# A change to a kernel

A Trainium2 kernel in Tile for eight cores. Each change is traced through the code before it is run; then its result is given, and at the end why.

## The inputs

From the reference program:

~~~python
kernel_name = 'mk_conv_preact_d2_conv_nhwc768_r4_ce2305'
~~~

The reference program's inputs, by name, type and shape, before any split over the cores:

~~~text
x: bfloat16 [64, 14, 14, 192]
L0_conv_qkv_w: bfloat16 [576, 192]
L0_conv_qkv_b: bfloat16 [576]
L0_conv_rel_pos_h: bfloat16 [27, 16]
L0_conv_rel_pos_w: bfloat16 [27, 16]
L0_conv_proj_w: bfloat16 [192, 192]
L0_conv_proj_b: bfloat16 [192]
L1_conv_qkv_w: bfloat16 [192, 576]
L1_conv_qkv_b: bfloat16 [576]
L1_conv_proj_w: bfloat16 [192, 192]
L1_conv_proj_b: bfloat16 [192]
L1_conv_rel_pos_h: bfloat16 [63, 16]
L1_conv_rel_pos_w: bfloat16 [63, 16]
~~~

## The kernel

This version passes the check below.

~~~python
from contextlib import ExitStack
import ml_dtypes
import numpy as np
import concourse.bass as bass
from concourse import mybir
BF = mybir.dt.bfloat16
F32 = mybir.dt.float32
ALU = mybir.AluOpType
ACTF = mybir.ActivationFunctionType
C = 192
T = 196
NIMG = 8
WIN = 76.0
LMIN = 1e-30
GRP = 4
XE = 316
TILE_HEADS = [(0,), (0, 1), (1,), (1, 2), (2,)]
TILE_BLOCK = [0, 1, 3, 4, 6]
TILE_TOK = [0, 128, 60, 188, 120]
def input_shard_spec():
    return {"x": (("core_a", "core_b", "hbm"), None, None, None)}
def const_tables():
    b = np.zeros((128, 128 + 84 + 1024 + 640), np.float32)
    b[:, 0:128] = np.eye(128)
    s78 = b[:, 128:212].reshape(128, 6, 14)
    sel = b[:, 212:1236].reshape(128, 4, 256)
    oh = b[:, 1236:1876]
    for j in range(6):
        for k in range(13):
            s78[13 * j + k, j, k] = 1.0
    for tri in range(4):
        sel[3 * tri + 2, tri, 8:8 + T] = -1.0
    t = np.arange(T)
    for j in range(3):
        for k in range(13):
            oh[48 + 13 * j + k, j * T:(j + 1) * T] = t // 14 == 13 - k
            oh[87 + 13 * j + k, j * T:(j + 1) * T] = t % 14 == 13 - k
    oh[126, 0:T] = -1.0
    oh[127, T:2 * T] = -1.0
    f = np.zeros((128, 96 + 6 + 6 + 7), np.float32)
    p = np.arange(128)
    f[:96, 0:96] = p[:96, None] // 6 == p[None, :96] // 6
    f[:96, 96:102] = p[:96, None] // 16 == np.arange(6)[None]
    f[:, 102:108] = 0.25 * f[:, 96:102]
    for blk, (lo, hi) in enumerate(((0, 128), (0, 68), (68, 128), (0, 128), (0, 8), (8, 128), (0, 76))):
        f[lo:hi, 108 + blk] = 1.0
    return b.astype(ml_dtypes.bfloat16), f
def fview(ap, off, dims):
    return bass.AP(ap.tensor, ap.offset + off, [list(ap.ap[0])] + [list(d) for d in dims])
def kernel(tc, ins, outs):
    nc = tc.nc
    with ExitStack() as st:
        _kernel(tc, nc, st, ins, outs)
def _kernel(tc, nc, st, ins, outs):
    V, S, P, PE, SP = nc.vector, nc.scalar, nc.gpsimd, nc.tensor, nc.sync
    cpool = st.enter_context(tc.sbuf_pool(name="const", bufs=1))
    ptpool = st.enter_context(tc.sbuf_pool(name="pt", bufs=2))
    wpool = st.enter_context(tc.sbuf_pool(name="work", bufs=2))
    ps_s = st.enter_context(tc.psum_pool(name="ps_s", bufs=4))
    ps_o = st.enter_context(tc.psum_pool(name="ps_o", bufs=1))
    ps_m = st.enter_context(tc.psum_pool(name="ps_m", bufs=3))
    def ct(shape, dt, name):
        return cpool.tile(shape, dt, name=name)
    x, out = ins["x"], outs[0]
    tb, tf = const_tables()
    dcb = nc.inline_tensor(tb.view(np.uint8), name="tb").bitcast(BF)
    dcf = nc.inline_tensor(tf.view(np.uint8), name="tf").bitcast(F32)
    cb = ct([128, 1236], BF, "cb")
    cf = ct([128, 115], F32, "cf")
    oh = ct([128, 640], BF, "oh")
    ident = cb[:, 0:128]
    S78 = cb[0:78, 128:212]
    sel = cb[:, 212:1236].rearrange("p (a b) -> p a b", a=4)
    G, m6, m6q, m7 = cf[0:96, 0:96], cf[0:96, 96:102], cf[0:96, 102:108], cf[:, 108:115]
    Kp = [ct([128, 2, 2, GRP, 640], BF, f"Kp{g}") for g in range(2)]
    xall = ct([98, NIMG, 2, C], BF, "xall")
    xin = [xall[:, i] for i in range(NIMG)]
    ylast = ct([98, 2 * C + 2], BF, "ylast")
    V.memset(ylast[:, 2 * C:], 0.0)
    xv = x.rearrange("b h w c -> b (h w) c").rearrange("b (p k) c -> b p k c", k=2)
    w0q = ct([96, 6, C], BF, "w0q")
    w0p = ct([96, 2, C], BF, "w0p")
    wS = [ct([97, 2, 3 * C], BF, f"wS{l}") for l in range(2)]
    wP = [ct([97, 2, C], BF, f"wP{l}") for l in range(2)]
    rp = ct([27, 4, 16], BF, "rp")
    xg = x.rearrange("b h w c -> b (h w) c").rearrange("b (p k) c -> p b (k c)", k=2)
    xa = xall[:].rearrange("p b k c -> p b (k c)")
    S.dma_start(out=cb[:, 0:212], in_=dcb[:, 0:212])
    SP.dma_start(out=xa[:, 0:2], in_=xg[:, 0:2])
    S.dma_start(out=xa[:, 2:GRP], in_=xg[:, 2:GRP])
    SP.dma_start(out=w0q[:], in_=ins["L0_conv_qkv_w"].rearrange("(a p) c -> p a c", p=96))
    S.dma_start(out=cf[:], in_=dcf[:])
    for k, nm in enumerate(("h", "w")):
        for l in range(2):
            (SP, S)[k].dma_start(out=rp[:, 2 * l + k, :], in_=ins[f"L{l}_conv_rel_pos_{nm}"][0:27, :])
    S.dma_start(out=oh[:], in_=dcb[:, 1236:1876])
    SP.dma_start(out=wS[0][96:97, 0, :], in_=ins["L0_conv_qkv_b"][:].unsqueeze(0))
    SP.dma_start(out=cb[:, 212:1236], in_=dcb[:, 212:1236])
    S.dma_start(out=w0p[:], in_=ins["L0_conv_proj_w"].rearrange("(a p) c -> p a c", p=96))
    S.dma_start(out=wP[0][96:97, 0, :], in_=ins["L0_conv_proj_b"][:].unsqueeze(0))
    def late_loads():
        SP.dma_start(out=xa[:, GRP:], in_=xg[:, GRP:])
        SP.dma_start(out=wS[1][0:96], in_=ins["L1_conv_qkv_w"].rearrange("(a p) c -> p a c", p=96))
        SP.dma_start(out=wP[1][0:96], in_=ins["L1_conv_proj_w"].rearrange("(a p) c -> p a c", p=96))
        P.dma_start(out=wS[1][96:97, 0, :], in_=ins["L1_conv_qkv_b"][:].unsqueeze(0))
        P.dma_start(out=wP[1][96:97, 0, :], in_=ins["L1_conv_proj_b"][:].unsqueeze(0))
        SP.dma_start(out=Kp[1][:].rearrange("p a b c d -> p (a b c) d"),
                     in_=oh[:].unsqueeze(1).to_broadcast([128, 16, 640]))
    mhalf = ct([96, 8], F32, "mhalf")
    V.memset(mhalf[:], -0.5)
    ones = ct([128, 98], BF, "ones")
    V.memset(ones[:], 1.0)
    nset = 2
    xh = [[ct([97, 2, XE], BF, f"xh{g}_{i}") for i in range(GRP)] for g in range(nset)]
    Tq = ct([96, 2, GRP, T], BF, "Tq")
    Tk = ct([96, 2, GRP, T], BF, "Tk")
    aTq = ct([96, 2, GRP, T], BF, "aTq")
    relS = ct([78, 2, 2, GRP, T], BF, "relS")
    cB = [ct([96, 2, 6, 14], BF, f"cB{n}") for n in range(GRP)]
    lm = ct([128, 2 * NIMG], F32, "lm")
    Qp = [ct([128, 4, GRP, T], BF, f"Qp{g}") for g in range(nset)]
    Vp = [[ct([128, 7, 4, 17], BF, f"Vp{g}_{i}") for i in range(GRP)] for g in range(nset)]
    OT = [ct([97, 2, T], BF, f"OT{i}") for i in range(2)]
    xT = [[ct([96, 2, T], BF, f"xT{l}_{i}") for i in range(NIMG)] for l in range(2)]
    MT = [ct([128, T], BF, f"MT{i}") for i in range(4)]
    Mb = [ct([128, 2, 128], BF, f"M{i}") for i in range(2)]
    for i in range(GRP):
        P.memset(xh[0][i][96:97, 0, :], 1.0)
    def presets():
        for g in range(nset):
            for i in range(GRP):
                if g:
                    P.memset(xh[g][i][96:97, 0, :], 1.0)
                P.tensor_copy(out=Vp[g][i][:, :, :, 16], in_=m7.unsqueeze(2).to_broadcast([128, 7, 4]))
            P.memset(Mb[g][:], 0.0)
            P.memset(OT[g][96:97, 0, :], 1.0)
    def preset_k():
        for i in range(GRP):
            (S.copy if i < 2 else P.tensor_copy)(out=Kp[0][:, i // 2, i % 2], in_=oh[:].unsqueeze(1).to_broadcast([128, 4, 640]))
    W6 = [[ct([96, 14, 78], BF, f"W6_{l}{k}") for k in range(2)] for l in range(2)]
    def weights0():
        for ci in range(2):
            pw = ps_m.tile([96, 576], BF, name="pw", tag="m")
            for a in range(6):
                PE.transpose(pw[:, a * 96:(a + 1) * 96], w0q[:, a, ci * 96:(ci + 1) * 96], ident[0:96, 0:96])
            V.tensor_copy(out=wS[0][0:96, ci, :], in_=pw[:])
        pw = ps_m.tile([96, 2, C], BF, name="pwp", tag="m")
        for ci in range(2):
            for a in range(2):
                PE.transpose(pw[:, ci, a * 96:(a + 1) * 96], w0p[:, a, ci * 96:(ci + 1) * 96], ident[0:96, 0:96])
        V.tensor_copy(out=wP[0][0:96], in_=pw[:])
    def relweights():
        rep = ct([27, 4, 6, 16], BF, "rep")
        V.tensor_copy(out=rep[:], in_=rp[:].unsqueeze(2).to_broadcast([27, 4, 6, 16]))
        pr = ps_m.tile([96, 4, 28], BF, name="pr", tag="m")
        for k in range(4):
            PE.transpose(pr[:, k, 0:27], rep[:, k].rearrange("p a b -> p (a b)"), ident[0:27, 0:27])
        R = ct([96, 4, 28], F32, "R")
        V.tensor_copy(out=R[:, :, 0:27], in_=pr[:, :, 0:27])
        D = ct([96, 4, 14, 13], F32, "D")
        for k in range(4):
            V.tensor_tensor(out=D[:, k], in0=fview(R[:, k], 0, [[1, 14], [1, 13]]),
                            in1=fview(R[:, k], 13, [[1, 14], [0, 13]]), op=ALU.subtract)
        for l in range(2):
            if l == 1:
                yield
            for k in range(2):
                eng = V if (l == 0 and k == 0) else P
                d = D[:, 2 * l + k]
                for a in range(0, 14, 7):
                    eng.tensor_tensor(
                        out=fview(W6[l][k][:], a * 78, [[78, 7], [13, 6], [1, 13]]),
                        in0=fview(d, a * 13, [[13, 7], [0, 6], [1, 13]]),
                        in1=fview(m6, 0, [[0, 7], [1, 6], [0, 13]]), op=ALU.mult)
    def prep_a(l, i):
        if l == 0:
            pt = ps_m.tile([96, 2, T], BF, name="pxt", tag="m")
            for k in range(2):
                for ci in range(2):
                    PE.transpose(pt[:, ci, k * 98:(k + 1) * 98], xin[i][:, k, ci * 96:(ci + 1) * 96],
                                 ident[0:98, 0:98])
            (S.copy if i in (1, 3) else V.tensor_copy)(out=fview(xT[0][i][:], 0, [[T, 2], [1, 2], [2, 98]]),
                          in_=pt[:].rearrange("p a (k t) -> p a k t", k=2))
    def prep_b(l, stt):
        sv = stt[:].rearrange("p a b s -> p (a b) s")
        me, v0, mo, v1 = (sv[:, :, q] for q in (1, 2, 4, 5))
        w = wpool.tile([96, 8, 8], F32, name="gnw")
        rr = wpool.tile([96, 2, 8], F32, name="gnr")
        V.tensor_add(out=rr[:, 0, :], in0=me, in1=mo)
        V.tensor_add(out=w[:, 0, :], in0=v0, in1=v1)
        V.tensor_mul(out=w[:, 1, :], in0=me, in1=me)
        V.tensor_mul(out=w[:, 2, :], in0=mo, in1=mo)
        V.tensor_add(out=w[:, 1, :], in0=w[:, 1, :], in1=w[:, 2, :])
        V.tensor_scalar(out=w[:, 1, :], in0=w[:, 1, :], scalar1=98.0, scalar2=None, op0=ALU.mult)
        V.tensor_add(out=rr[:, 1, :], in0=w[:, 0, :], in1=w[:, 1, :])
        return rr, w
    def prep_b2(rr, w):
        pg = ps_m.tile([96, 16], F32, name="pg", tag="m")
        PE.matmul(pg[:], G, rr[:].rearrange("p a b -> p (a b)"), start=True, stop=True)
        gs = wpool.tile([96, 2, 8], F32, name="gns")
        V.tensor_copy(out=gs[:].rearrange("p a b -> p (a b)"), in_=pg[:])
        mr = wpool.tile([96, 2, 8], F32, name="gmr")
        V.tensor_scalar(out=mr[:, 0, :], in0=gs[:, 0, :], scalar1=1.0 / 12.0, scalar2=None, op0=ALU.mult)
        V.tensor_scalar(out=w[:, 3, :], in0=gs[:, 1, :], scalar1=1.0 / 1176.0, scalar2=1e-5,
                        op0=ALU.mult, op1=ALU.add)
        V.tensor_mul(out=w[:, 4, :], in0=mr[:, 0, :], in1=mr[:, 0, :])
        V.tensor_sub(out=w[:, 5, :], in0=w[:, 3, :], in1=w[:, 4, :])
        P.tensor_tensor(out=mr[:, 1, :], in0=w[:, 5, :], in1=mhalf[:], op=ALU.pow)
        return mr
    def prep_c(l, g, n, i, mr, eng):
        h = xh[g][n]
        for ci in range(2):
            s = 2 * n + ci
            eng.tensor_scalar(out=h[0:96, ci, 0:T], in0=xT[l][i][:, ci, :], scalar1=mr[:, 0, s:s + 1],
                              scalar2=mr[:, 1, s:s + 1], op0=ALU.subtract, op1=ALU.mult)
        eng.tensor_copy(out=h[0:97, 0, T:XE], in_=h[0:97, 0, 0:XE - T])
        eng.tensor_copy(out=h[0:96, 1, T:XE], in_=h[0:96, 1, 0:XE - T])
    def prep_qk(l, g, n, exact):
        for w in range(2):
            p = ps_m.tile([96, 2, T], F32, name="pqk", tag="m")
            for u in range(2):
                for ci in range(2):
                    kk = 97 if ci == 0 else 96
                    c0 = (2 * w + u) * 96
                    PE.matmul(p[:, u], wS[l][0:kk, ci, c0:c0 + 96], xh[g][n][0:kk, ci, 0:T],
                              start=ci == 0, stop=ci == 1)
            if w == 0:
                S.copy(out=Tq[:, :, n, :], in_=p[:])
            else:
                S.activation(out=Tk[:, :, n, :], in_=p[:], func=ACTF.Copy, scale=0.25)
                if not exact:
                    kc = wpool.tile([96, 2, 14], F32, name="kc")
                    V.tensor_reduce(out=kc[:], in_=fview(p[:], 0, [[T, 2], [1, 14], [14, 14]]),
                                    axis=mybir.AxisListType.X, op=ALU.max, apply_absolute_value=True)
                    P.tensor_tensor(out=cB[n][:], in0=kc[:].unsqueeze(2).to_broadcast([96, 2, 6, 14]),
                                    in1=fview(m6q, 0, [[0, 2], [1, 6], [0, 14]]), op=ALU.mult)
            yield
        if not exact:
            V.tensor_single_scalar(out=aTq[:, :, n, :].bitcast(mybir.dt.uint16), in_=Tq[:, :, n, :].bitcast(mybir.dt.uint16),
                                   scalar=0x7FFF, op=ALU.bitwise_and)
    def prep_rel(l, g):
        for u in range(2):
            for k in range(2):
                for hf in range(2):
                    p = ps_m.tile([78, 7, GRP, 14], F32, name="prl", tag="m")
                    for a in range(7):
                        pos = hf * 7 + a
                        src = Tq[:, u]
                        if k == 0:
                            rhs = fview(src, pos * 14, [[T, GRP], [1, 14]])
                        else:
                            rhs = fview(src, pos, [[T, GRP], [14, 14]])
                        PE.matmul(p[:, a], W6[l][k][:, pos, :], rhs, start=True, stop=True)
                    dst = relS[:, k, u]
                    if k == 0:
                        o = fview(dst, hf * 98, [[14, 7], [T, GRP], [1, 14]])
                    else:
                        o = fview(dst, hf * 7, [[1, 7], [T, GRP], [14, 14]])
                    (S.copy if hf else V.tensor_copy)(out=o, in_=p[:])
                    yield
    def prep_dma(g):
        for v in range(2):
            SP.dma_start(out=Qp[g][0:48, v::2], in_=Tq[48 * v:48 * v + 48])
            for j in range(3):
                r = 48 * v + 16 * j
                (SP if j < 2 else P).dma_start(
                    out=Kp[g][16 * j:16 * j + 16, v, :, :, j * T:(j + 1) * T].rearrange("p a b c -> p (a b) c"),
                    in_=Tk[r:r + 16].rearrange("p a b c -> p (a b) c"))
    def prep_dma_rel(g):
        for k in range(2):
            for v in range(2):
                SP.dma_start(out=Qp[g][48 + 39 * k:87 + 39 * k, v::2], in_=relS[39 * v:39 * v + 39, k])
    mcnt = [0]
    mtof = {}
    def shift_rows(l, g, n, i, M, floor):
        pm = ps_m.tile([128, T], BF, name="pm", tag="m")
        PE.transpose(pm[:, T - 128:T], M[:, 1, :], ident)
        PE.transpose(pm[:, 0:128], M[:, 0, :], ident)
        mt = MT[mcnt[0] % 4]
        mcnt[0] += 1
        if floor:
            V.tensor_scalar(out=mt[:], in0=pm[:], scalar1=0.0, scalar2=None, op0=ALU.max)
        else:
            V.tensor_copy(out=mt[:], in_=pm[:])
        P.dma_start(out=Qp[g][126:127, :, n, :], in_=mt[0:12:3, :])
        P.dma_start(out=Qp[g][127:128, :, n, :], in_=mt[1:12:3, :])
        mtof[(l, i)] = mt
    def boundsteps(l, g, n, i):
        M = Mb[mcnt[0] % 2]
        red = wpool.tile([128, 2, 2, 2, 6], F32, name="red")
        for qc in range(2):
            q0 = 0 if qc == 0 else T - 128
            p = ps_m.tile([128, 2, 2, 6, 14], F32, name="pu", tag="m")
            for u in range(2):
                PE.matmul(p[:, 0, u], aTq[:, u, n, q0:q0 + 128], cB[n][:, u], start=True, stop=False,
                          skip_group_check=True)
                PE.matmul(p[:, 0, u], relS[:, 1, u, n, q0:q0 + 128], S78, start=False, stop=True,
                          skip_group_check=True)
                PE.matmul(p[:, 1, u], relS[:, 0, u, n, q0:q0 + 128], S78, start=True, stop=True,
                          skip_group_check=True)
            V.tensor_reduce(out=red[:, qc], in_=p[:], axis=mybir.AxisListType.X, op=ALU.max)
            yield
        V.scalar_tensor_tensor(out=fview(M[:], 0, [[128, 2], [1, 12]]),
                               in0=red[:, :, 0].rearrange("p a u h -> p a (u h)"), scalar=-WIN,
                               in1=red[:, :, 1].rearrange("p a u h -> p a (u h)"), op0=ALU.add, op1=ALU.add)
        yield
        yield
        yield
        shift_rows(l, g, n, i, M, True)
        yield
    def maxsteps(l, g, n, i):
        M = Mb[mcnt[0] % 2]
        for qc in range(2):
            q0 = 0 if qc == 0 else T - 128
            for pr in range(6):
                s = ps_s.tile([128, 2, T], F32, name="mx", tag="s")
                if pr < 4:
                    PE.matmul(s[:], Qp[g][0:126, pr, n, q0:q0 + 128], Kp[g][0:126, pr % 2, pr // 2, n, 0:2 * T],
                              start=True, stop=True)
                    o = M[:, qc, 3 * pr:3 * pr + 2]
                else:
                    for e in range(2):
                        tri = 2 * (pr - 4) + e
                        PE.matmul(s[:, e, :], Qp[g][0:126, tri, n, q0:q0 + 128],
                                  Kp[g][0:126, tri % 2, tri // 2, n, 2 * T:3 * T], start=True, stop=True)
                    o = fview(M[:, qc], 6 * (pr - 4) + 2, [[3, 2]])
                V.tensor_reduce(out=o, in_=s[:], axis=mybir.AxisListType.X, op=ALU.max)
                yield
        shift_rows(l, g, n, i, M, False)
        yield
    def prep_v(l, g, n):
        p = ps_m.tile([128, 7, 4, 16], F32, name="pv", tag="m")
        for t in range(5):
            hs = TILE_HEADS[t]
            b = TILE_BLOCK[t]
            for ci in range(2):
                kk = 97 if ci == 0 else 96
                w = wS[l][0:kk, ci, :]
                rhs = fview(w, 2 * C + 16 * hs[0], [[16, len(hs)], [48, 4], [1, 16]])
                PE.matmul(p[:, b:b + len(hs)], xh[g][n][0:kk, ci, TILE_TOK[t]:TILE_TOK[t] + 128], rhs,
                          start=ci == 0, stop=ci == 1)
        V.tensor_tensor(out=Vp[g][n][:, :, :, 0:16], in0=p[:],
                        in1=m7.unsqueeze(2).unsqueeze(3).to_broadcast([128, 7, 4, 16]), op=ALU.mult)
    pend = []
    now = [0]
    def at(delay, fn):
        pend.append((now[0] + delay, len(pend), fn))
    def tick():
        now[0] += 1
        while True:
            due = [e for e in pend if e[0] <= now[0]]
            if not due:
                return
            e = min(due, key=lambda e: e[0])
            pend.remove(e)
            e[2]()
    def flush():
        while pend:
            tick()
    def attn(l, g, n, i, each=None, exact=False, done=None):
        mt = mtof[(l, i)]
        PT = ptpool.tile([128, 20, T], BF, name="PT")
        box = {}
        def pv(tri):
            if tri == 0:
                box["o"] = ps_o.tile([128, 2, 4, 51], F32, name="po", tag="o")
            o = box["o"]
            for qc in range(2):
                q0 = 0 if qc == 0 else T - 128
                for tt in range(5):
                    hs = TILE_HEADS[tt]
                    b = TILE_BLOCK[tt]
                    PE.matmul(o[:, qc, tri, hs[0] * 17:(hs[-1] + 1) * 17], PT[:, 5 * tri + tt, q0:q0 + 128],
                              Vp[g][n][:, b:b + len(hs), tri, :], start=tt == 0, stop=tt == 4,
                              skip_group_check=True)
            if tri == 3:
                norm()
                at(4, transp)
        def norm():
            ov = box["o"][:].rearrange("p a b (c d) -> p (a b c) d", d=17)
            rec = wpool.tile([128, 24], F32, name="rec")
            on = wpool.tile([128, 2, C], BF, name="on")
            box["on"] = on
            if exact:
                V.reciprocal(out=rec[:], in_=ov[:, :, 16])
            else:
                k = l * NIMG + i
                lc = wpool.tile([128, 24], F32, name="lc")
                V.tensor_scalar(out=lc[:], in0=ov[:, :, 16], scalar1=LMIN, scalar2=None, op0=ALU.max)
                V.reciprocal(out=rec[:], in_=lc[:])
            V.tensor_tensor(out=on[:].rearrange("p a (c d) -> p (a c) d", d=16), in0=ov[:, :, 0:16],
                            in1=rec[:].unsqueeze(2).to_broadcast([128, 24, 16]), op=ALU.mult)
            if not exact:
                V.tensor_reduce(out=lm[:, k:k + 1], in_=lc[:], axis=mybir.AxisListType.X, op=ALU.min)
                if k == 2 * NIMG - 1:
                    flag()
        def transp():
            on = box["on"]
            pt = ps_m.tile([96, 2, T], BF, name="pot", tag="m")
            for ci in range(2):
                PE.transpose(pt[:, ci, T - 128:T], on[:, 1, ci * 96:(ci + 1) * 96], ident)
                PE.transpose(pt[:, ci, 0:128], on[:, 0, ci * 96:(ci + 1) * 96], ident)
            V.tensor_copy(out=OT[i % 2][0:96], in_=pt[:])
            at(2, proj)
        def proj():
            ot = OT[i % 2]
            if l == 0:
                p = ps_m.tile([96, 2, T], F32, name="pp", tag="m")
                for co in range(2):
                    for ci in range(2):
                        kk = 97 if ci == 0 else 96
                        PE.matmul(p[:, co, :], wP[l][0:kk, ci, co * 96:(co + 1) * 96], ot[0:kk, ci, :],
                                  start=ci == 0, stop=ci == 1)
                V.tensor_tensor(out=xT[1][i][:], in0=p[:], in1=xT[0][i][:], op=ALU.add)
            else:
                p = ps_m.tile([98, 2, C], F32, name="pf", tag="m")
                for k in range(2):
                    for ci in range(2):
                        kk = 97 if ci == 0 else 96
                        PE.matmul(p[:, k, :], ot[0:kk, ci, k::2], wP[l][0:kk, ci, :],
                                  start=ci == 0, stop=False, skip_group_check=True)
                    for ci in range(2):
                        PE.matmul(p[:, k, ci * 96:(ci + 1) * 96], xT[1][i][:, ci, k::2],
                                  ident[0:96, 0:96], start=False, stop=ci == 1, skip_group_check=True)
                if i == NIMG - 1:
                    V.tensor_copy(out=ylast[:, 0:2 * C], in_=p[:].rearrange("p k c -> p (k c)"))
                else:
                    V.tensor_copy(out=xin[i], in_=p[:])
            if done is not None:
                done(i)
        for b in range(10):
            s = ps_s.tile([128, 2, T], F32, name="sc", tag="s")
            for q in range(2):
                t = 2 * b + q
                tri, tt = divmod(t, 5)
                PE.matmul(s[:, q, :], Kp[g][:, tri % 2, tri // 2, n, tt * 128:(tt + 1) * 128], Qp[g][:, tri, n, :],
                          start=True, stop=tt < 3, skip_group_check=True)
                if tt >= 3:
                    PE.matmul(s[:, q, :], sel[:, tri, (tt - 3) * 128:(tt - 2) * 128], mt[:],
                              start=False, stop=True, skip_group_check=True)
            S.activation(out=PT[:, 2 * b:2 * b + 2, :], in_=s[:], func=ACTF.Exp)
            if b in (2, 4, 7, 9):
                at(3, lambda tri=(2, 4, 7, 9).index(b): pv(tri))
            tick()
            if each is not None:
                each(b)
    def prep(l, g, grp, exact=False):
        lead = l == 0 and g == 0 and not exact
        stt = wpool.tile([96, GRP, 2, 6], F32, name="stt")
        for n, i in enumerate(grp):
            if l == 1 and n == GRP - 1:
                for _ in range(7):
                    yield
            if l == 0 and not exact:
                prep_a(l, i)
            for ci in range(2):
                V.bn_stats(out=stt[:, n, ci, :], in_=xT[l][i][:, ci, :])
            yield
        rr, w = prep_b(l, stt)
        for _ in range(0 if lead else 3):
            yield
        mr = prep_b2(rr, w)
        for _ in range(1 if lead else 4):
            yield
        for n, i in enumerate(grp):
            prep_c(l, g, n, i, mr, V)
            if n % 2:
                yield
        for n, i in enumerate(grp):
            for _ in prep_qk(l, g, n, exact):
                pass
            if lead:
                warm(1)
            yield
        prep_dma(g)
        for q, _ in enumerate(prep_rel(l, g)):
            if lead:
                warm(1)
            if q % 2:
                yield
        prep_dma_rel(g)
        if exact:
            for n, i in enumerate(grp):
                prep_v(l, g, n)
            return
        bs = [boundsteps(l, g, n, grp[n]) for n in range(2)]
        for f in bs:
            next(f)
            next(f)
            if lead:
                prep_v(l, g, bs.index(f))
            yield
        if not lead:
            for n in range(GRP):
                prep_v(l, g, n)
                if n % 2:
                    yield
        for f in bs:
            drain(f)
            yield
        if lead:
            for n in range(2, GRP):
                prep_v(l, g, n)
    def drain(gen):
        if gen is not None:
            for _ in gen:
                pass
    A, B = list(range(GRP)), list(range(GRP, NIMG))
    every = ct([98, NIMG - 1, 8, 2 * C], BF, "every")
    elast = ct([98, 8, 2 * C + 2], BF, "elast")
    ov = out.rearrange("b h w c -> b (h w) c").rearrange("(r b) (p k) c -> b p r (k c)", r=8, k=2)
    ALL8 = [list(range(8))]
    def send(cc, i):
        if i < NIMG - 1:
            cc.remote_dma_broadcast_einops(every[:, i], xin[i].rearrange("p k c -> p (k c)"),
                                           remote_sem=cc.sems[i], repeat="R p f -> S p R f")
        else:
            cc.remote_dma_broadcast_einops(elast[:], ylast[:], remote_sem=cc.sems[i], repeat="R p f -> S p R f")
    def store(cc, i):
        if i < NIMG - 1:
            cc.wait_inc(cc.sems[i], 16, acquire=[every[:, i]])
            SP.dma_start(out=ov[i], in_=every[:, i])
        else:
            cc.wait_inc(cc.sems[i], 16, acquire=[elast[:]])
            SP.dma_start(out=ov[i], in_=elast[:, :, 0:2 * C])
    def stage(l, g, grp, side, cc=None):
        def done(i):
            if cc is not None:
                send(cc, i)
                if i > 0:
                    store(cc, i - 1)
        for n, i in enumerate(grp):
            nxt = boundsteps(l, g, n + 2, grp[n + 2]) if n + 2 < GRP else None
            def each(b):
                if side is not None:
                    next(side, None)
                if nxt is not None:
                    next(nxt, None)
            attn(l, g, n, i, each, done=done)
            drain(nxt)
        drain(side)
    def flag():
        f = wpool.tile([128, 2], F32, name="f")
        V.tensor_reduce(out=f[:, 0:1], in_=lm[:], axis=mybir.AxisListType.X, op=ALU.min)
        fb = wpool.tile([128, 1], BF, name="fb")
        V.tensor_scalar(out=fb[:], in0=f[:, 0:1], scalar1=LMIN, scalar2=None, op0=ALU.is_le)
        pf = ps_m.tile([98, 1], F32, name="pfl", tag="m")
        PE.matmul(pf[:], ones[:], fb[:], start=True, stop=True)
        V.tensor_copy(out=ylast[:, 2 * C:2 * C + 1], in_=pf[:])
    wz = ct([128, 2, T], BF, "wz")
    V.memset(wz[:], 0.0)
    def warm(n):
        for _ in range(n):
            s = ps_s.tile([128, 2, T], F32, name="wm", tag="s")
            PE.matmul(s[:], wz[:, 0, 0:128], wz[:], start=True, stop=True)
    order = tc.manual_schedule(engines={mybir.EngineType.PE})
    order.__enter__()
    pre = prep(0, 0, A)
    warm(8)
    for _ in range(4):
        next(pre)
    warm(14)
    next(pre)
    rw = relweights()
    weights0()
    next(rw)
    presets()
    preset_k()
    warm(10)
    drain(pre)
    late_loads()
    drain(rw)
    stage(0, 0, A, prep(0, 1, B))
    stage(0, 1, B, prep(1, 0, A))
    with tc.collective(replica_groups=ALL8, shared_outs=[every[:], elast[:]], sems=NIMG) as cc:
        stage(1, 0, A, prep(1, 1, B), cc)
        stage(1, 1, B, None, cc)
        flush()
        order.__exit__(None, None, None)
        store(cc, NIMG - 1)
    fs = ct([1, 1], F32, "fs")
    V.tensor_reduce(out=fs[:], in_=elast[0:1, :, 2 * C], axis=mybir.AxisListType.X, op=ALU.add)
    fi = ct([1, 1], mybir.dt.int32, "fi")
    V.tensor_copy(out=fi[:], in_=fs[:])
    redo = nc.values_load(fi[0:1, 0:1], min_val=0, max_val=1024)
    with tc.If(redo > 0):
        for l in range(2):
            for g, grp in enumerate((A, B)):
                drain(prep(l, g, grp, True))
                for n, i in enumerate(grp):
                    drain(maxsteps(l, g, n, i))
                    attn(l, g, n, i, None, True)
                    flush()
        with tc.collective(replica_groups=ALL8, shared_outs=[every[:], elast[:]], sems=NIMG) as cc:
            for i in range(NIMG):
                send(cc, i)
            for i in range(NIMG):
                store(cc, i)
~~~

## The check

Each version is built for the chip and then run in the instruction-level simulator with its race detector on. The run must end, and the outputs must be finite and agree with the reference within bounds. A version can fail by a data race, a semaphore race, a deadlock, NaN or inf, wrong values, a read of memory that it has not written, or a refusal by the build. The simulator fills memory that was never written with NaN and refuses most reads of bytes that still belong to an earlier tile. Tile gives a tile its slot at its first write; tiles of one tag take their slots in the order in which the code first writes them, while other ready work may be reordered; a deadlock over slots is found when the kernel is built.

## Change 1, to the kernel above

~~~diff
--- before.py
+++ after.py
@@ -20,28 +20,26 @@
 def input_shard_spec():
     return {"x": (("core_a", "core_b", "hbm"), None, None, None)}
 def const_tables():
-    b = np.zeros((128, 128 + 84 + 1024 + 640), np.float32)
+    b = np.zeros((128, 128 + 84 + 640), np.float32)
     b[:, 0:128] = np.eye(128)
     s78 = b[:, 128:212].reshape(128, 6, 14)
-    sel = b[:, 212:1236].reshape(128, 4, 256)
-    oh = b[:, 1236:1876]
+    oh = b[:, 212:852]
     for j in range(6):
         for k in range(13):
-            s78[13 * j + k, j, k] = 1.0
-    for tri in range(4):
-        sel[3 * tri + 2, tri, 8:8 + T] = -1.0
+            s78[13 * j + k, j, k] = 1.0 + 2.0 ** -7
     t = np.arange(T)
     for j in range(3):
         for k in range(13):
             oh[48 + 13 * j + k, j * T:(j + 1) * T] = t // 14 == 13 - k
             oh[87 + 13 * j + k, j * T:(j + 1) * T] = t % 14 == 13 - k
     oh[126, 0:T] = -1.0
+    oh[126, 2 * T:3 * T] = -1.0
     oh[127, T:2 * T] = -1.0
     f = np.zeros((128, 96 + 6 + 6 + 7), np.float32)
     p = np.arange(128)
     f[:96, 0:96] = p[:96, None] // 6 == p[None, :96] // 6
     f[:96, 96:102] = p[:96, None] // 16 == np.arange(6)[None]
-    f[:, 102:108] = 0.25 * f[:, 96:102]
+    f[:, 102:108] = 0.25 * (1.0 + 2.0 ** -7) * f[:, 96:102]
     for blk, (lo, hi) in enumerate(((0, 128), (0, 68), (68, 128), (0, 128), (0, 8), (8, 128), (0, 76))):
         f[lo:hi, 108 + blk] = 1.0
     return b.astype(ml_dtypes.bfloat16), f
@@ -65,12 +63,11 @@
     tb, tf = const_tables()
     dcb = nc.inline_tensor(tb.view(np.uint8), name="tb").bitcast(BF)
     dcf = nc.inline_tensor(tf.view(np.uint8), name="tf").bitcast(F32)
-    cb = ct([128, 1236], BF, "cb")
+    cb = ct([128, 212], BF, "cb")
     cf = ct([128, 115], F32, "cf")
     oh = ct([128, 640], BF, "oh")
     ident = cb[:, 0:128]
     S78 = cb[0:78, 128:212]
-    sel = cb[:, 212:1236].rearrange("p (a b) -> p a b", a=4)
     G, m6, m6q, m7 = cf[0:96, 0:96], cf[0:96, 96:102], cf[0:96, 102:108], cf[:, 108:115]
     Kp = [ct([128, 2, 2, GRP, 640], BF, f"Kp{g}") for g in range(2)]
     xall = ct([98, NIMG, 2, C], BF, "xall")
@@ -78,8 +75,9 @@
     ylast = ct([98, 2 * C + 2], BF, "ylast")
     V.memset(ylast[:, 2 * C:], 0.0)
     xv = x.rearrange("b h w c -> b (h w) c").rearrange("b (p k) c -> b p k c", k=2)
-    w0q = ct([96, 6, C], BF, "w0q")
-    w0p = ct([96, 2, C], BF, "w0p")
+    scratch = Kp[1][0:96, 0, 0].rearrange("p a b -> p (a b)")
+    w0q = scratch[:, 0:6 * C].rearrange("p (a b) -> p a b", a=6)
+    w0p = scratch[:, 6 * C:8 * C].rearrange("p (a b) -> p a b", a=2)
     wS = [ct([97, 2, 3 * C], BF, f"wS{l}") for l in range(2)]
     wP = [ct([97, 2, C], BF, f"wP{l}") for l in range(2)]
     rp = ct([27, 4, 16], BF, "rp")
@@ -88,15 +86,14 @@
     S.dma_start(out=cb[:, 0:212], in_=dcb[:, 0:212])
     SP.dma_start(out=xa[:, 0:2], in_=xg[:, 0:2])
     S.dma_start(out=xa[:, 2:GRP], in_=xg[:, 2:GRP])
-    SP.dma_start(out=w0q[:], in_=ins["L0_conv_qkv_w"].rearrange("(a p) c -> p a c", p=96))
+    SP.dma_start(out=w0q, in_=ins["L0_conv_qkv_w"].rearrange("(a p) c -> p a c", p=96))
     S.dma_start(out=cf[:], in_=dcf[:])
     for k, nm in enumerate(("h", "w")):
         for l in range(2):
             (SP, S)[k].dma_start(out=rp[:, 2 * l + k, :], in_=ins[f"L{l}_conv_rel_pos_{nm}"][0:27, :])
-    S.dma_start(out=oh[:], in_=dcb[:, 1236:1876])
+    S.dma_start(out=oh[:], in_=dcb[:, 212:852])
     SP.dma_start(out=wS[0][96:97, 0, :], in_=ins["L0_conv_qkv_b"][:].unsqueeze(0))
-    SP.dma_start(out=cb[:, 212:1236], in_=dcb[:, 212:1236])
-    S.dma_start(out=w0p[:], in_=ins["L0_conv_proj_w"].rearrange("(a p) c -> p a c", p=96))
+    S.dma_start(out=w0p, in_=ins["L0_conv_proj_w"].rearrange("(a p) c -> p a c", p=96))
     S.dma_start(out=wP[0][96:97, 0, :], in_=ins["L0_conv_proj_b"][:].unsqueeze(0))
     def late_loads():
         SP.dma_start(out=xa[:, GRP:], in_=xg[:, GRP:])
@@ -119,10 +116,11 @@
     cB = [ct([96, 2, 6, 14], BF, f"cB{n}") for n in range(GRP)]
     lm = ct([128, 2 * NIMG], F32, "lm")
     Qp = [ct([128, 4, GRP, T], BF, f"Qp{g}") for g in range(nset)]
+    Qc = [ct([128, 4, GRP, T], BF, f"Qc{g}") for g in range(nset)]
     Vp = [[ct([128, 7, 4, 17], BF, f"Vp{g}_{i}") for i in range(GRP)] for g in range(nset)]
     OT = [ct([97, 2, T], BF, f"OT{i}") for i in range(2)]
-    xT = [[ct([96, 2, T], BF, f"xT{l}_{i}") for i in range(NIMG)] for l in range(2)]
-    MT = [ct([128, T], BF, f"MT{i}") for i in range(4)]
+    xT = [[ct([96, 2, T], BF, f"xT_{i}") for i in range(NIMG)]] * 2
+    MT = [ct([12, T], BF, f"MT{i}") for i in range(4)]
     Mb = [ct([128, 2, 128], BF, f"M{i}") for i in range(2)]
     for i in range(GRP):
         P.memset(xh[0][i][96:97, 0, :], 1.0)
@@ -157,7 +155,7 @@
             PE.transpose(pr[:, k, 0:27], rep[:, k].rearrange("p a b -> p (a b)"), ident[0:27, 0:27])
         R = ct([96, 4, 28], F32, "R")
         V.tensor_copy(out=R[:, :, 0:27], in_=pr[:, :, 0:27])
-        D = ct([96, 4, 14, 13], F32, "D")
+        D = ct([96, 4, 14, 13], BF, "D")
         for k in range(4):
             V.tensor_tensor(out=D[:, k], in0=fview(R[:, k], 0, [[1, 14], [1, 13]]),
                             in1=fview(R[:, k], 13, [[1, 14], [0, 13]]), op=ALU.subtract)
@@ -261,6 +259,7 @@
     def prep_dma(g):
         for v in range(2):
             SP.dma_start(out=Qp[g][0:48, v::2], in_=Tq[48 * v:48 * v + 48])
+            SP.dma_start(out=Qc[g][0:48, v::2], in_=Tq[48 * v:48 * v + 48])
             for j in range(3):
                 r = 48 * v + 16 * j
                 (SP if j < 2 else P).dma_start(
@@ -270,8 +269,8 @@
         for k in range(2):
             for v in range(2):
                 SP.dma_start(out=Qp[g][48 + 39 * k:87 + 39 * k, v::2], in_=relS[39 * v:39 * v + 39, k])
+                SP.dma_start(out=Qc[g][48 + 39 * k:87 + 39 * k, v::2], in_=relS[39 * v:39 * v + 39, k])
     mcnt = [0]
-    mtof = {}
     def shift_rows(l, g, n, i, M, floor):
         pm = ps_m.tile([128, T], BF, name="pm", tag="m")
         PE.transpose(pm[:, T - 128:T], M[:, 1, :], ident)
@@ -279,12 +278,13 @@
         mt = MT[mcnt[0] % 4]
         mcnt[0] += 1
         if floor:
-            V.tensor_scalar(out=mt[:], in0=pm[:], scalar1=0.0, scalar2=None, op0=ALU.max)
+            V.tensor_scalar(out=mt[:], in0=pm[0:12], scalar1=0.0, scalar2=None, op0=ALU.max)
         else:
-            V.tensor_copy(out=mt[:], in_=pm[:])
+            V.tensor_copy(out=mt[:], in_=pm[0:12])
         P.dma_start(out=Qp[g][126:127, :, n, :], in_=mt[0:12:3, :])
         P.dma_start(out=Qp[g][127:128, :, n, :], in_=mt[1:12:3, :])
-        mtof[(l, i)] = mt
+        P.dma_start(out=Qc[g][127:128, :, n, :], in_=mt[1:12:3, :])
+        P.dma_start(out=Qc[g][126:127, :, n, :], in_=mt[2:12:3, :])
     def boundsteps(l, g, n, i):
         M = Mb[mcnt[0] % 2]
         red = wpool.tile([128, 2, 2, 2, 6], F32, name="red")
@@ -358,7 +358,6 @@
         while pend:
             tick()
     def attn(l, g, n, i, each=None, exact=False, done=None):
-        mt = mtof[(l, i)]
         PT = ptpool.tile([128, 20, T], BF, name="PT")
         box = {}
         def pv(tri):
@@ -433,11 +432,8 @@
             for q in range(2):
                 t = 2 * b + q
                 tri, tt = divmod(t, 5)
-                PE.matmul(s[:, q, :], Kp[g][:, tri % 2, tri // 2, n, tt * 128:(tt + 1) * 128], Qp[g][:, tri, n, :],
-                          start=True, stop=tt < 3, skip_group_check=True)
-                if tt >= 3:
-                    PE.matmul(s[:, q, :], sel[:, tri, (tt - 3) * 128:(tt - 2) * 128], mt[:],
-                              start=False, stop=True, skip_group_check=True)
+                PE.matmul(s[:, q, :], Kp[g][:, tri % 2, tri // 2, n, tt * 128:(tt + 1) * 128],
+                          (Qc if tt >= 3 else Qp)[g][:, tri, n, :], start=True, stop=True)
             S.activation(out=PT[:, 2 * b:2 * b + 2, :], in_=s[:], func=ACTF.Exp)
             if b in (2, 4, 7, 9):
                 at(3, lambda tri=(2, 4, 7, 9).index(b): pv(tri))
@@ -451,16 +447,16 @@
             if l == 1 and n == GRP - 1:
                 for _ in range(7):
                     yield
-            if l == 0 and not exact:
+            if l == 0:
                 prep_a(l, i)
             for ci in range(2):
                 V.bn_stats(out=stt[:, n, ci, :], in_=xT[l][i][:, ci, :])
             yield
         rr, w = prep_b(l, stt)
-        for _ in range(0 if lead else 3):
+        for _ in range(0 if lead else 4):
             yield
         mr = prep_b2(rr, w)
-        for _ in range(1 if lead else 4):
+        for _ in range(1 if lead else 5):
             yield
         for n, i in enumerate(grp):
             prep_c(l, g, n, i, mr, V)
@@ -485,6 +481,7 @@
             return
         bs = [boundsteps(l, g, n, grp[n]) for n in range(2)]
         for f in bs:
+            next(f)
             next(f)
             next(f)
             if lead:
@@ -547,12 +544,12 @@
         pf = ps_m.tile([98, 1], F32, name="pfl", tag="m")
         PE.matmul(pf[:], ones[:], fb[:], start=True, stop=True)
         V.tensor_copy(out=ylast[:, 2 * C:2 * C + 1], in_=pf[:])
-    wz = ct([128, 2, T], BF, "wz")
+    wz = ct([128, 128], BF, "wz")
     V.memset(wz[:], 0.0)
     def warm(n):
         for _ in range(n):
             s = ps_s.tile([128, 2, T], F32, name="wm", tag="s")
-            PE.matmul(s[:], wz[:, 0, 0:128], wz[:], start=True, stop=True)
+            PE.matmul(s[:].rearrange("p a b -> p (a b)")[:, 0:384], wz[:], wz[:].unsqueeze(1).to_broadcast([128, 3, 128]), start=True, stop=True)
     order = tc.manual_schedule(engines={mybir.EngineType.PE})
     order.__enter__()
     pre = prep(0, 0, A)
@@ -584,6 +581,7 @@
     V.tensor_copy(out=fi[:], in_=fs[:])
     redo = nc.values_load(fi[0:1, 0:1], min_val=0, max_val=1024)
     with tc.If(redo > 0):
+        SP.dma_start(out=xa[:], in_=xg[:])
         for l in range(2):
             for g, grp in enumerate((A, B)):
                 drain(prep(l, g, grp, True))
~~~

### Trace

1. The hunks in order.
 - `const_tables`: `sel` is dropped, `oh` moves to columns 212:852, `s78` and `m6q` scale by 1+2^-7, and `oh[126, 2T:3T] = -1`.
 - `cb` shrinks to 212 columns.
 - `w0q` and `w0p` become views of `Kp[1]`.
 - Loads are re-indexed.
 - `Qc[2]` is new, the two `xT` lists become one, and `MT` has 12 rows.
 - `D` becomes bf16.
 - `prep_dma` and `prep_dma_rel` also fill `Qc`.
 - `shift_rows` writes 12 rows and sends four DMAs.
 - In `attn` the `sel` matmul goes and `Qc` serves `tt >= 3`.
 - `prep`: `prep_a` also runs when exact, yields go 3→4 and 4→5, and there is a third `next(f)`.
 - `wz` is 128 wide and `warm` broadcasts it.
 - The redo reloads `xa`.

2. Table widths: 128+84+640 = 852, and `dcb[:, 212:852]` is 640 columns, matching `oh`. 1+2^-7 needs seven mantissa bits, which bf16 has, so `S78` holds it exactly. Could scaling lower the bound where a relative term is negative? `s78[..., k]` is filled for k = 0..12 of 14, so column 13 is zero and the maximum over the relative part is at least 0. The bound only rises.

3. Are the shift rows right? Each triple has tokens 0..587 over five tiles of 128. Tiles 0..2 cover 0..383: head 0 (0..195) and head 1 (196..383). Row 126 is -1 on 0..195 and row 127 on 196..391; `Qp` row 126 carries `mt[0:12:3]` and row 127 `mt[1:12:3]`. Tiles 3 and 4 cover 384..639: head 1 tokens 384..391 through row 127 (`Qc` row 127 = `mt[1:12:3]`) and head 2 tokens 392..587 through the new row 126 (`Qc` row 126 = `mt[2:12:3]`, rows 2, 5, 8, 11). The old `sel` had -1 at 8..203 past 384, the same tokens 392..587. Columns 588..639 are masked by `m7` in `Vp` as before. `maxsteps` uses only rows 0:126, so the new -1s do not enter it.

4. Who writes `Qc` before its first read? Rows 0:48 for triples v::2 (0,2 and 1,3) come from `Tq`; rows 48:87 and 87:126 from `relS`; rows 126 and 127 from `shift_rows` for each n. That is all 128 rows, for every n, before `attn` of that n. Nothing is left unwritten.

5. The score matmuls: two q halves of `s` lie in one bank (2·196·4 = 1568 bytes), each a single `start=True, stop=True`. The Trainium skill's PSUM page says a first matmul clears bits over the bank, not data. Nothing later accumulates on the first half, so its data stands.

6. Space per partition: `Qc` adds 2·6272 = 12544. Removed: `cb` 2048, `w0q` 2304, `w0p` 768, eight `xT` 6272, `D` 1456, `wz` 528, together 13376. The total falls.

7. `scratch = Kp[1][0:96, 0, 0]` flattens to 2560 columns; 8·192 = 1536 fit. Its DMA writes come first, `weights0` transposes read them, and `late_loads` then overwrites `Kp[1]` later in program order on the same tile, so Tile orders the write after the reads. `weights0` is before `late_loads`, so there is no cycle.

8. Single `xT`: `proj` at l = 0 does `out=xT[1][i]`, `in1=xT[0][i]`, an identical elementwise range in place. Could `bn_stats` for layer 1 read image 3 too early? With the last b at tick N, pv falls at N+3, transpose at N+7, proj at N+9, which is call 8 of the next stage. `prep(1,0)` reaches image 3 after 3+7 yields, at call 11. The later program position gets the dependency. In redo the original layer-0 values are gone, but `SP.dma_start(out=xa[:], in_=xg[:])` and the now unconditional `prep_a` rebuild them.

9. `warm`: output 128×384 flat, moving operand [128,3,128] with step 0, at 384 fp32 = 1536 bytes, one bank. Flat output with a 3-D moving operand already occurs in `pv` (34 columns against [2,17]). The result is never read. `D` in bf16 rounds once, and multiplying by a 0/1 mask then gives the same `W6`.

10. Yield counts. Before `bs`, a non-lead prep yields 4+4+5+2+4+4 = 23, so `bs` starts at call 24; for l = 1 at call 31, ending at call 36 of 40. `prep_qk` begins at call 16, after `nxt` for n = 3 has read `aTq` and `cB` at calls 11 and 12. `relS` is overwritten later still.

11. The third `next(f)`. `boundsteps` takes `M = Mb[mcnt[0] % 2]` at its first step, and `mcnt` changes only in `shift_rows`. Steps 1 and 2 are the two reductions; step 3 is `scalar_tensor_tensor(out=fview(M...` and stops at the first of three bare yields. f0 starts at mcnt = c; f1 also starts at c, since f0 has not shifted. So both hold the same M. Formerly f0 wrote and transposed M inside its drain before f1 wrote. Now f0 writes M, f1 overwrites it, then f0's drain transposes f1's values. The first image of each group takes the second image's shift. Tile orders all these accesses, so it is no race.

12. Does that change the result? The shift is per head and query, `mt` is subtracted from every key of that head, and `norm` divides by the column-16 sum of the same exponentials. A wrong shift cancels unless exp overflows or underflows. The shift is max(0, bound − 76), so while both images' bounds stay below 76 it is zero either way. For larger bounds, overflow needs a true score about 88 above the other image's shift. Underflow to `LMIN` raises `flag`, whose redo runs `maxsteps` and its shift one image at a time. Overflow would give an infinite sum and NaN, which `is_le` does not flag. The input scale is not in the printed lines. The bound sums |q| times a per-column maximum of |k|, a loose one; very large logits would push nearly every sum under `LMIN` and make the fast path pointless, so small logits are the plausible design point.

13. `MT` with 12 rows: `pm[0:12]` starts at partition 0 as `mt` does, and every slice ends at row 11 at most. The removed `mt[:]` matmul reader leaves only DMA readers, which Tile tracks before the slot is rewritten four images later.

14. Weighing: layout, coverage, space and order close. The one real defect is the shared M of step 11, whose effect cancels in the normalisation unless scores are far above 76. The riskiest new access is f1's write of M before f0's transpose; the division by the column-16 sum in `norm` absorbs it. The forecast is a pass, with NaN from exp the main residual risk.

Verdict before the run: it passes the check (chance of passing: 70 in 100).

### Result

The version produced NaN or inf.

~~~text
concourse.bass_interp.WorkerFailure: Worker process crashed during simulation: 1 (exit code 1)
Worker 1 raised bass_rust.NonfiniteError: dt.float32@sc_682_set:[[392, 128], [1, 392]]_acted has 4 nonfinite elements, 0.007971938775510204%
~~~

## Trying a fix

Steps 11 and 12 found this: `sc_682` is an `attn` score tile, and the 4 nonfinite elements in Worker 1 fit `Exp` overflow under the neighbour's shift. Each live `boundsteps` needs its own `M`; `Mb[n % 2]` supplies it and keeps the third `next(f)`.

~~~diff
--- before.py
+++ after.py
@@ -287,5 +287,5 @@
         P.dma_start(out=Qc[g][126:127, :, n, :], in_=mt[2:12:3, :])
     def boundsteps(l, g, n, i):
-        M = Mb[mcnt[0] % 2]
+        M = Mb[n % 2]
         red = wpool.tile([128, 2, 2, 2, 6], F32, name="red")
         for qc in range(2):
~~~

Images 0 and 1 now keep separate bounds until their transposes, and images 2 and 3 start only after the earlier user of the same parity has drained. No tile, byte or yield is added. `maxsteps` still runs alone, so its choice by `mcnt` is safe. The remaining risk is a later fault hidden by the overflow, in the `Qc` rows, the shared `xT` or the redo arm; steps 3, 4 and 8 make that unlikely. Chance of passing: 88 in 100.

The patched version passed the check.

The run confirms that separate `M` buffers remove the nonfinite values, and that nothing behind them fails this check; the patched version was not run on a chip. The patch cures the fault: each image transposes its own bounds. It gives up nothing and keeps the third `next(f)`. `maxsteps` needs no mending, since each call is drained before the next. No run tested the `Qc`, `xT` or scratch hunks alone.

## Why change 1 failed

The rule comes from the code: where a second taker of a rotating buffer can write it, in program order, before the first taker's last read, the choice must differ between them, by an index of their own or by a counter that advances when the buffer is taken. Before the change both generators already picked the same buffer. What protected them was order: the write of M and its transposes lay in one drain, finished before the second generator wrote.

On a chip the borrowed shift is computed just the same, since Tile orders every access and the program itself holds the wrong values; exp would overflow there too (not run), so the harm is real and it is not true that only the checker objects.

The trace in hindsight. Step 11 found the fault exactly. Step 12 then excused it: "very large logits would push nearly every sum under `LMIN`" and "small logits are the plausible design point". That assumed the input scale. It also misread the design: the shift follows each image's own bound, so large logits alone need not trip `LMIN`; a bound far looser than the true maximum does. The printed code pointed the other way: `WIN = 76.0`, rows 126 and 127 of `Qp` and the four shift DMAs serve to hold the shifted scores below fp32's exp limit of about 88, while the redo path answers only sums that fall to `LMIN`. The step itself noted that overflow gives NaN which `is_le` does not flag, and step 14 still ranked it as residual.

Step 14 repeats the error: division by the column-16 sum cancels a wrong shift only while exp stays finite. Step 8's single `xT`, step 7's scratch and the `Qc` rows of step 3 stand; the patched version keeps them.

To carry over. When a change lets two generators run further before either is drained, check where each one picks its rotating buffer and whether the two picks differ or the first still finishes its reads before the second writes. Do not excuse a wrong softmax shift by cancellation unless the printed code keeps the scores less that wrong shift below the exp limit, and the sums away from underflow or caught by a redo.
